# A change to a kernel

A Trainium2 kernel in Tile for eight cores. Each change is traced through the code before it is run; then its result is given, and at the end why.

## The inputs

From the reference program:

~~~python
kernel_name = 'mk_prb_d1_jaxref_r4_57c1df'
_drawn_inputs = setup_float32
def setup_float32(seed: int=0):
    np.random.seed(seed)
    _w = jnp.asarray
    def _L0_attn_setup():
        import jax, jax.numpy as jnp
        import numpy as np
        HEADS = 16
        DIM_HEAD = 64
        B, T, C = (4, 512, 256)
        def apply_rope(x):
            d = x.shape[-1]
            seq_len = x.shape[1]
            inv_freq = 1.0 / 10000.0 ** (jnp.arange(0, d, 2, dtype=jnp.float32) / d)
            pos = jnp.arange(seq_len, dtype=jnp.float32)
            ang = pos[:, None] * inv_freq[None, :]
            sin = jnp.sin(ang)[None]
            cos = jnp.cos(ang)[None]
            x1, x2 = (x[..., 0::2], x[..., 1::2])
            rot = jnp.stack([x1 * cos - x2 * sin, x1 * sin + x2 * cos], axis=-1)
            return rot.reshape(x.shape)
        key = jax.random.key(0)
        ks = jax.random.split(key, 6)
        inner = HEADS * DIM_HEAD
        w = 0.02
        return {'x': jax.random.normal(ks[0], (B, T, C), dtype=jnp.float32), 'Wq': jax.random.normal(ks[1], (C, inner), dtype=jnp.float32) * w, 'Wk': jax.random.normal(ks[2], (C, inner), dtype=jnp.float32) * w, 'Wv': jax.random.normal(ks[3], (C, inner), dtype=jnp.float32) * w, 'Wo': jax.random.normal(ks[4], (inner, C), dtype=jnp.float32) * w, 'bo': jnp.zeros((C,), dtype=jnp.float32)}
    _L0_attn_in = _L0_attn_setup()
    def _L0_ffn_setup():
        import jax, jax.numpy as jnp
        import numpy as np
        B, S, D, E, H, K = (64, 512, 256, 32, 1024, 8)
        key = jax.random.key(0)
        k0, k1, k2, k3 = jax.random.split(key, 4)
        x = jax.random.normal(k0, (B, S, D), jnp.float32)
        gate_w = jax.random.normal(k1, (E, D), jnp.float32) * (1.0 / np.sqrt(D))
        gate_b = jnp.zeros((E,), jnp.float32)
        w1 = jax.random.normal(k2, (E, D + 1, H), jnp.float32) * (1.0 / np.sqrt(D + 1))
        w2 = jax.random.normal(k3, (E, H + 1, D), jnp.float32) * (1.0 / np.sqrt(H + 1))
        return {'x': x, 'gate_w': gate_w, 'gate_b': gate_b, 'w1': w1, 'w2': w2}
    _L0_ffn_in = _L0_ffn_setup()
    _d = {'L0_attn_x': _L0_attn_in['x'], 'L0_attn_Wq': _L0_attn_in['Wq'], 'L0_attn_Wk': _L0_attn_in['Wk'], 'L0_attn_Wv': _L0_attn_in['Wv'], 'L0_attn_Wo': _L0_attn_in['Wo'], 'L0_attn_bo': _L0_attn_in['bo'], 'L0_ffn_gate_w': _L0_ffn_in['gate_w'], 'L0_ffn_gate_b': _L0_ffn_in['gate_b'], 'L0_ffn_w1': _L0_ffn_in['w1'], 'L0_ffn_w2': _L0_ffn_in['w2']}
    _x0 = _d['L0_attn_x']
    _d['L0_attn_x'] = jax.random.normal(jax.random.fold_in(jax.random.key(0), 1), (4, 1024, 256), dtype=_x0.dtype)
    del _x0
    return _d
def setup_float32(seed=0):
    import zlib
    import numpy as np
    out = dict(_drawn_inputs(seed))
    spreads = {'L0_attn_bo': (0.0, 0.1), 'L0_ffn_gate_b': (0.0, 0.1)}
    factors = {'L0_attn_Wq': 8.0, 'L0_attn_Wk': 8.0, 'L0_attn_Wv': 3.311, 'L0_attn_Wo': 3.303}
    for name, (base, spread) in spreads.items():
        noise = np.random.default_rng([zlib.crc32(name.encode()), seed]).standard_normal(out[name].shape)
        drawn = base * np.exp(spread * noise) if base else spread * noise
        out[name] = jnp.asarray(drawn.astype(out[name].dtype))
    for name, factor in factors.items():
        out[name] = (out[name] * factor).astype(out[name].dtype)
    return out
def setup_inputs():
    return {k: jnp.asarray(v).astype(jnp.bfloat16) for k, v in setup_float32(0).items()}
~~~

## The kernel

This version passes the check below. Lines that stand in the diff are not repeated here, as marked.

~~~python
# ... lines 1 to 3 stand in the diff
from concourse import mybir
from concourse.libnrt import get_dma_mask_from_physical, PhysicalAddress
from concourse.replica_groups import logical_to_physical_core_id
BF = mybir.dt.bfloat16
F32 = mybir.dt.float32
ALU = mybir.AluOpType
ACTF = mybir.ActivationFunctionType
def input_shard_spec():
    return {
        "L0_attn_x": (("core_a", "core_b"), None, None),
        "L0_attn_Wq": (None, "hbm"),
        "L0_attn_Wk": (None, "hbm"),
        "L0_attn_Wv": (None, "hbm"),
        "L0_attn_Wo": ("hbm", None),
        "L0_ffn_gate_w": ("hbm", None),
        "L0_ffn_gate_b": ("hbm",),
        "L0_ffn_w1": (("hbm", "core_a", "core_b"), None, None),
        "L0_ffn_w2": (("hbm", "core_a", "core_b"), None, None),
    }
def _bf16(a):
    import ml_dtypes
    return np.ascontiguousarray(a.astype(ml_dtypes.bfloat16))
def _tables():
    d = np.arange(128) % 64
    inv = 1.0 / 10000.0 ** ((2.0 * (d // 2)) / 64.0)
    ang = inv.astype(np.float32)[:, None] * np.arange(1024, dtype=np.float32)[None, :]
    sign = np.where(d % 2 == 0, -1.0, 1.0)[:, None]
    return _bf16(np.stack([np.cos(ang), np.sin(ang) * sign], axis=1))
def kernel(tc, ins, outs):
    nc = tc.nc
    x_d = ins["L0_attn_x"]
# ... lines 35 to 43 stand in the diff
        wpool = es.enter_context(tc.tile_pool(name="work", bufs=2))
# ... lines 45 to 58 stand in the diff
        wq = cpool.tile([128, 2, HD], BF, name="wq")
        wk = cpool.tile([128, 2, HD], BF, name="wk")
# ... lines 61 to 179 stand in the diff
                i = 2 * k + i2
                for h in range(2):
                    for j in range(i + 1):
                        o = j * 256 + (128 if (i2 == 1 and j <= 2 * k) else 0)
                        nc.tensor.matmul(pv[:, i2 * 2 + h, :], pt[:, h, o:o + 128], v_sb[:, j, 2 * p + h, :], start=(j == 0), stop=(j == i))
            nc.vector.reciprocal(out=rec[:, p, k, :].unsqueeze(2), in_=pv[:, :, 64:65])
            nc.vector.tensor_tensor(
                out=o_sb[:, 2 * k:2 * k + 2, 128 * p:128 * p + 128].rearrange("p i (h d) -> p i h d", h=2),
# ... lines 188 to 232 stand in the diff
                    nc.tensor.matmul(ps[:, c * 16:(c + 1) * 16], xn[:, t, c * 128:(c + 1) * 128], m_tok[:, t, :], start=(t == 0), stop=(t == NT - 1))
            for hh in range(2):
# ... lines 235 to 255 stand in the diff
            for c in range(2):
                for e in range(4):
                    o = (c * 4 + e) * 4
                    for k in range(8):
                        nc.tensor.matmul(ps[:, o:o + 4], w2[:, e, k, c * 128:(c + 1) * 128], hT[:, (k * 4 + e) * 4:(k * 4 + e) * 4 + 4], start=False, stop=(k == 7), skip_group_check=True)
            for hh in range(2):
# ... lines 262 to 302 stand in the diff
                    dst = logical_to_physical_core_id(base, node)
                    pa = PhysicalAddress.from_phys(dst, node_id=node)
                    cc.remote_dma(allp[:, k, me], part[:, 2 * k:2 * k + 2, :], remote_sem=sems[2 + k], pid=pa.pnc, routing_id=pa.rid,
                                  dma_engine_mask=get_dma_mask_from_physical(arm.pa.phys, dst))
                    if me == 0:
# ... lines 308 to 362 stand in the diff
~~~

## The check

Each version is built for the chip and then run in the instruction-level simulator with its race detector on. The run must end, and the outputs must be finite and agree with the reference within bounds. A version can fail by a data race, a semaphore race, a deadlock, NaN or inf, wrong values, a read of memory that it has not written, or a refusal by the build. The simulator fills memory that was never written with NaN and refuses most reads of bytes that still belong to an earlier tile. Tile gives a tile its slot at its first write; tiles of one tag take their slots in the order in which the code first writes them, while other ready work may be reordered; a deadlock over slots is found when the kernel is built.

## Change 1, to the kernel above

~~~diff
--- before.py
+++ after.py
@@ -1,3 +1,4 @@
+from contextlib import ExitStack
 import numpy as np
 import concourse.bass as bass
 import concourse.tile as tile
@@ -35,9 +36,9 @@
     out_d = outs[0]
     T, C, HD = 1024, 256, 512
     NT = 8
+    E = mybir.EngineType
     tab_d = nc.inline_tensor(_tables(), name="ropetab")
     id_d = nc.inline_tensor(_bf16(np.eye(128)), name="identm")
-    from contextlib import ExitStack
     es = ExitStack()
     with es:
         cpool = es.enter_context(tc.tile_pool(name="const", bufs=1))
@@ -45,14 +46,13 @@
         ptpool = es.enter_context(tc.tile_pool(name="pt", bufs=3))
         ps2 = es.enter_context(tc.tile_pool(name="ps2", bufs=3, space=bass.MemoryType.PSUM))
         ps1 = es.enter_context(tc.tile_pool(name="ps1", bufs=2, space=bass.MemoryType.PSUM))
-        def S2(dt=F32):
+        es.enter_context(tc.manual_schedule())
+        def S2():
             return ps2.tile([128, 2, 512], F32, tag="s", name="s")
         def S1():
             return ps1.tile([128, 512], F32, tag="m", name="m")
         def S1b():
             return ps1.tile([128, 1024], BF, tag="m", name="mb")
-        SP = mybir.EngineType.SP
-        es.enter_context(tc.manual_schedule(engines={SP}))
         x_sb = cpool.tile([128, NT, C], BF, name="x_sb")
         x_v = x_d[:, :, :].rearrange("o (t p) c -> p (o t) c", p=128)
         ident = cpool.tile([128, 128], BF, name="ident")
@@ -61,119 +61,147 @@
         wv = cpool.tile([128, 2, HD], BF, name="wv")
         tab = cpool.tile([128, 2, T], BF, name="tab")
         gw = cpool.tile([16, C], BF, name="gw")
-        gb = cpool.tile([16, 1], BF, name="gb")
-        bo_b = cpool.tile([128, C], BF, name="bo_b")
+        gb = cpool.tile([1, 16], BF, name="gb")
         wo = cpool.tile([128, 4, C], BF, name="wo")
         w1 = cpool.tile([128, 4, 2, 1024], BF, name="w1")
         w1b = cpool.tile([4, 1024], BF, name="w1b")
         w2 = cpool.tile([128, 4, 8, C], BF, name="w2")
         w2b = cpool.tile([4, C], BF, name="w2b")
-        def ldw(w, n):
-            return dict(out=w[:], in_=ins["L0_attn_" + n][:, :].rearrange("(c p) n -> p c n", p=128))
-        nc.sync.dma_start(out=x_sb[:, 0:2, :], in_=x_v[:, 0:2, :])
-        nc.scalar.dma_start(out=ident[:], in_=id_d[:, :])
-        nc.scalar.dma_start(**ldw(wq, "Wq"))
-        nc.sync.dma_start(out=x_sb[:, 2:4, :], in_=x_v[:, 2:4, :])
-        nc.sync.dma_start(**ldw(wk, "Wk"))
-        nc.scalar.dma_start(out=tab[:], in_=tab_d[:, :, :])
-        nc.sync.dma_start(**ldw(wv, "Wv"))
-        nc.sync.dma_start(out=x_sb[:, 4:8, :], in_=x_v[:, 4:8, :])
-        def load_late(g):
-            if g == 0:
-                nc.sync.dma_start(out=gw[:], in_=ins["L0_ffn_gate_w"][:, :])
-                nc.sync.dma_start(out=gb[:], in_=ins["L0_ffn_gate_b"][:].unsqueeze(1))
-                nc.sync.dma_start(out=bo_b[:], in_=ins["L0_attn_bo"][:].partition_broadcast(128))
-                nc.sync.dma_start(out=w1b[:], in_=ins["L0_ffn_w1"][:, 256, :])
-                nc.sync.dma_start(out=w2b[:], in_=ins["L0_ffn_w2"][:, 1024, :])
-            if g == 1:
-                nc.sync.dma_start(out=wo[:], in_=ins["L0_attn_Wo"][:, :].rearrange("(k p) n -> p k n", p=128))
-            for e in (2 * (g % 2), 2 * (g % 2) + 1):
-                if g < 2:
-                    nc.sync.dma_start(out=w1[:, e], in_=ins["L0_ffn_w1"][e, 0:256, :].rearrange("(c p) h -> p c h", p=128))
-                else:
-                    nc.sync.dma_start(out=w2[:, e], in_=ins["L0_ffn_w2"][e, 0:1024, :].rearrange("(k p) o -> p k o", p=128))
-        oneh = ident[0:4, 0:4].unsqueeze(2).to_broadcast([4, 4, 4])
         stats = cpool.tile([128, NT, 6], F32, name="stats")
         mv = cpool.tile([128, NT, 2], F32, name="mv")
         rstd = cpool.tile([128, NT], F32, name="rstd")
         nmr = cpool.tile([128, NT], F32, name="nmr")
         veps = cpool.tile([128, NT], F32, name="veps")
         mhalf = cpool.tile([128, 2], F32, name="mhalf")
-        nc.gpsimd.memset(mhalf[:], -0.5)
         xn = cpool.tile([128, NT, C], BF, name="xn")
         xnT = cpool.tile([128, 2, T], BF, name="xnT")
-        xb = cpool.tile([128, NT, C], F32, name="xb")
         qk = cpool.tile([128, 2, 4, T], BF, name="qk")
         v_sb = cpool.tile([128, NT, 8, 65], BF, name="v_sb")
-        nc.gpsimd.memset(v_sb[:, :, :, 64:65], 1.0)
-        def prep(k):
+        o_sb = cpool.tile([128, NT, HD], BF, name="o_sb")
+        rec = cpool.tile([128, 4, 4, 4], F32, name="rec")
+        mT = cpool.tile([128, T], BF, name="mT")
+        oT = cpool.tile([128, C], BF, name="oT")
+        m_tok = cpool.tile([128, NT, 16], BF, name="m_tok")
+        snd1 = cpool.tile([128, 8, 8], BF, name="snd1")
+        rcv1 = cpool.tile([128, 8, 8], BF, name="rcv1")
+        snd2 = cpool.tile([128, 8, 8], BF, name="snd2")
+        rcv2 = cpool.tile([128, 8, 8], BF, name="rcv2")
+        gwT = cpool.tile([128, 2, 16], BF, name="gwT")
+        ones1 = cpool.tile([1, 512], BF, name="ones1")
+        ex = cpool.tile([16, T], F32, name="ex")
+        rp = cpool.tile([16, T], F32, name="rp")
+        mx = cpool.tile([16, 8], F32, name="mx")
+        mxe = cpool.tile([16, 8], F32, name="mxe")
+        nmx = cpool.tile([16, 1], F32, name="nmx")
+        sm = cpool.tile([16, 1], F32, name="sm")
+        rs = cpool.tile([16, 1], F32, name="rs")
+        drs = cpool.tile([16, 16], BF, name="drs")
+        mt = cpool.tile([128, 2, 4, 4], BF, name="mt")
+        hT = cpool.tile([128, 128], BF, name="hT")
+        orv = cpool.tile([128, 2, 4, 4], BF, name="orv")
+        part = cpool.tile([128, NT, C], BF, name="part")
+        allp = cpool.tile([128, 4, 8, 2, C], BF, name="allp")
+        oneh = ident[0:4, 0:4].unsqueeze(2).to_broadcast([4, 4, 4])
+        o_v = out_d[:, :, :].rearrange("b (t p) c -> p b t c", p=128)
+        def ldw(w, n):
+            return dict(out=w[:], in_=ins["L0_attn_" + n][:, :].rearrange("(c p) n -> p c n", p=128))
+        def ld_tab(a, b, eng):
+            eng.dma_start(out=tab[:, :, a:b], in_=tab_d[:, :, a:b])
+        def ld_w1(e, c):
+            nc.sync.dma_start(out=w1[:, e, c], in_=ins["L0_ffn_w1"][e, c * 128:(c + 1) * 128, :])
+        def ld_w2(e, h):
+            nc.sync.dma_start(out=w2[:, e, 4 * h:4 * h + 4], in_=ins["L0_ffn_w2"][e, 512 * h:512 * h + 512, :].rearrange("(k p) o -> p k o", p=128))
+        def ln_a(k):
             sl = slice(2 * k, 2 * k + 2)
-            tk = slice(256 * k, 256 * k + 256)
             for t in (2 * k, 2 * k + 1):
                 nc.vector.bn_stats(out=stats[:, t, :], in_=x_sb[:, t, :])
             for t in (2 * k, 2 * k + 1):
                 nc.vector.bn_aggr(out=mv[:, t, :], in_=stats[:, t, :])
             nc.vector.tensor_scalar(out=veps[:, sl], in0=mv[:, sl, 1], scalar1=1e-5, scalar2=None, op0=ALU.add)
             nc.gpsimd.tensor_tensor(out=rstd[:, sl], in0=veps[:, sl], in1=mhalf[:], op=ALU.pow)
+        def ln_b(k, act=False):
+            sl = slice(2 * k, 2 * k + 2)
             nc.vector.scalar_tensor_tensor(out=nmr[:, sl], in0=mv[:, sl, 0], scalar=-1.0, in1=rstd[:, sl], op0=ALU.mult, op1=ALU.mult)
             for t in (2 * k, 2 * k + 1):
-                nc.vector.tensor_scalar(out=xn[:, t, :], in0=x_sb[:, t, :], scalar1=rstd[:, t:t + 1], scalar2=nmr[:, t:t + 1], op0=ALU.mult, op1=ALU.add)
+                if act and t % 2 == 1:
+                    nc.scalar.activation(out=xn[:, t, :], in_=x_sb[:, t, :], func=ACTF.Identity, scale=rstd[:, t:t + 1], bias=nmr[:, t:t + 1])
+                else:
+                    nc.vector.tensor_scalar(out=xn[:, t, :], in0=x_sb[:, t, :], scalar1=rstd[:, t:t + 1], scalar2=nmr[:, t:t + 1], op0=ALU.mult, op1=ALU.add)
+        def tr(k, act=False):
+            tk = slice(256 * k, 256 * k + 256)
             tp = S1b()
             for c in range(2):
                 for i2 in range(2):
                     o = (c * 2 + i2) * 128
                     nc.tensor.transpose(out=tp[:, o:o + 128], in_=xn[:, 2 * k + i2, c * 128:(c + 1) * 128], identity=ident[:])
-            nc.vector.tensor_copy(out=xnT[:, :, tk], in_=tp[:, 0:512].rearrange("p (c t) -> p c t", c=2))
-            for qi, w in enumerate((wq, wk)):
-                ps = S2()
-                pv = ps[:].rearrange("p a (b t) -> p (a b) t", b=2)
-                for p in range(4):
-                    for c in range(2):
-                        nc.tensor.matmul(pv[:, p, :], w[:, c, p * 128:(p + 1) * 128], xnT[:, c, tk], start=(c == 0), stop=(c == 1))
-                xt = wpool.tile([128, 4, 256], BF, tag="xt", name="xt")
-                nc.scalar.copy(out=xt[:], in_=pv)
-                xr = wpool.tile([128, 4, 256], BF, tag="xr", name="xr")
-                nc.sync.dma_start(out=xr[0::2], in_=xt[1::2])
-                nc.sync.dma_start(out=xr[1::2], in_=xt[0::2])
-                t1 = wpool.tile([128, 4, 256], BF, tag="t1", name="t1")
-                nc.vector.tensor_tensor(out=t1[:], in0=xt[:], in1=tab[:, 0, tk].unsqueeze(1).to_broadcast([128, 4, 256]), op=ALU.mult)
-                t2 = wpool.tile([128, 4, 256], BF, tag="t2", name="t2")
-                nc.vector.tensor_tensor(out=t2[:], in0=xr[:], in1=tab[:, 1, tk].unsqueeze(1).to_broadcast([128, 4, 256]), op=ALU.mult)
-                nc.vector.tensor_tensor(out=qk[:, qi, :, tk], in0=t1[:], in1=t2[:], op=ALU.add)
+            src = tp[:, 0:512].rearrange("p (c t) -> p c t", c=2)
+            if act:
+                nc.scalar.copy(out=xnT[:, :, tk], in_=src)
+            else:
+                nc.vector.tensor_copy(out=xnT[:, :, tk], in_=src)
+        st = {}
+        def pj_m(k, qi):
+            tk = slice(256 * k, 256 * k + 256)
+            w = (wq, wk)[qi]
+            ps = S2()
+            pv = ps[:].rearrange("p a (b t) -> p (a b) t", b=2)
+            for p in range(4):
+                for c in range(2):
+                    nc.tensor.matmul(pv[:, p, :], w[:, c, p * 128:(p + 1) * 128], xnT[:, c, tk], start=(c == 0), stop=(c == 1))
+            st["ps", k, qi] = pv
+        def pj_e(k, qi):
+            tk = slice(256 * k, 256 * k + 256)
+            xt = wpool.tile([128, 4, 256], BF, tag="xt", name="xt")
+            nc.scalar.copy(out=xt[:], in_=st["ps", k, qi])
+            xr = wpool.tile([128, 4, 256], BF, tag="xr", name="xr")
+            nc.sync.dma_start(out=xr[0::2], in_=xt[1::2])
+            nc.sync.dma_start(out=xr[1::2], in_=xt[0::2])
+            st["xt", k, qi] = xt
+            st["xr", k, qi] = xr
+        def rp_1(k, qi):
+            tk = slice(256 * k, 256 * k + 256)
+            t1 = wpool.tile([128, 4, 256], BF, tag="t1", name="t1")
+            nc.vector.tensor_tensor(out=t1[:], in0=st["xt", k, qi][:], in1=tab[:, 0, tk].unsqueeze(1).to_broadcast([128, 4, 256]), op=ALU.mult)
+            st["t1", k, qi] = t1
+        def rp_2(k, qi):
+            tk = slice(256 * k, 256 * k + 256)
+            t2 = wpool.tile([128, 4, 256], BF, tag="t2", name="t2")
+            nc.vector.tensor_tensor(out=t2[:], in0=st["xr", k, qi][:], in1=tab[:, 1, tk].unsqueeze(1).to_broadcast([128, 4, 256]), op=ALU.mult)
+            nc.vector.tensor_tensor(out=qk[:, qi, :, tk], in0=st["t1", k, qi][:], in1=t2[:], op=ALU.add)
+        def pv_m(k):
             ps = S2()
             for i2 in range(2):
                 t = 2 * k + i2
                 for c in range(2):
                     nc.tensor.matmul(ps[:, i2, :], xnT[:, c, t * 128:(t + 1) * 128], wv[:, c, :], start=(c == 0), stop=(c == 1))
-            nc.scalar.copy(out=v_sb[:, sl, :, 0:64], in_=ps[:].rearrange("p i (h d) -> p i h d", h=8))
-        def prep_res(k):
-            for t in (2 * k, 2 * k + 1):
-                nc.gpsimd.tensor_tensor(out=xb[:, t, :], in0=x_sb[:, t, :], in1=bo_b[:], op=ALU.add)
-        o_sb = cpool.tile([128, NT, HD], BF, name="o_sb")
-        rec = cpool.tile([128, 4, 4, 4], F32, name="rec")
-        def scores(k, p):
-            pt = ptpool.tile([128, 2, 1920], BF, tag="pt", name="pt")
-            for u in range(k + 1):
-                ps = S2()
-                for jj in range(2):
-                    j = 2 * u + jj
-                    q0 = 256 * k + (128 if j == 2 * k + 1 else 0)
-                    N = 256 * (k + 1) - q0
-                    for h in range(2):
-                        r = slice(64 * h, 64 * h + 64)
-                        nc.tensor.matmul(ps[:, h, jj * 256:jj * 256 + N], qk[r, 1, p, j * 128:(j + 1) * 128], qk[r, 0, p, q0:q0 + N], start=True, stop=True)
-                W = 512 if u < k else 384
-                nc.scalar.activation(out=pt[:, :, 512 * u:512 * u + W], in_=ps[:, :, 0:W], func=ACTF.Exp, scale=0.125)
-            b = 512 * k
-            for h in range(2):
-                dv = pt[:, h, b:b + 512].rearrange("p (j x) -> p j x", j=2)[:, :, 0:128] if k < 3 else None
-                if dv is None:
+            st["pv", k] = ps
+        def pv_e(k):
+            nc.scalar.copy(out=v_sb[:, 2 * k:2 * k + 2, :, 0:64], in_=st["pv", k][:].rearrange("p i (h d) -> p i h d", h=8))
+        units = [(k, p, u) for k in range(4) for p in range(4) for u in [k] + list(range(k))]
+        def s_mm(k, p, u):
+            ps = S2()
+            for jj in range(2):
+                j = 2 * u + jj
+                q0 = 256 * k + (128 if j == 2 * k + 1 else 0)
+                N = 256 * (k + 1) - q0
+                for h in range(2):
+                    r = slice(64 * h, 64 * h + 64)
+                    nc.tensor.matmul(ps[:, h, jj * 256:jj * 256 + N], qk[r, 1, p, j * 128:(j + 1) * 128], qk[r, 0, p, q0:q0 + N], start=True, stop=True)
+            st["s", k, p, u] = ps
+        def s_exp(k, p, u):
+            if u == k:
+                st["pt", k, p] = ptpool.tile([128, 2, 1920], BF, tag="pt", name="pt")
+            pt = st["pt", k, p]
+            W = 512 if u < k else 384
+            nc.scalar.activation(out=pt[:, :, 512 * u:512 * u + W], in_=st["s", k, p, u][:, :, 0:W], func=ACTF.Exp, scale=0.125)
+            if u == k:
+                b = 512 * k
+                for h in range(2):
                     for jj in range(2):
-                        nc.gpsimd.affine_select(out=pt[:, h, b + 256 * jj:b + 256 * jj + 128], in_=pt[:, h, b + 256 * jj:b + 256 * jj + 128], pattern=[[1, 128]], compare_op=ALU.is_ge, fill=0.0, base=0, channel_multiplier=-1)
-                else:
-                    nc.gpsimd.affine_select(out=dv, in_=dv, pattern=[[0, 2], [1, 128]], compare_op=ALU.is_ge, fill=0.0, base=0, channel_multiplier=-1)
-            return pt
-        def av(k, p, pt):
+                        o = b + 256 * jj
+                        nc.gpsimd.affine_select(out=pt[:, h, o:o + 128], in_=pt[:, h, o:o + 128], pattern=[[1, 128]], compare_op=ALU.is_ge, fill=0.0, base=0, channel_multiplier=-1)
+        def av(k, p):
+            pt = st["pt", k, p]
             ps = S1()
             pv = ps[:, 0:260].rearrange("p (n d) -> p n d", n=4)
             for i2 in range(2):
@@ -188,45 +216,35 @@
                 in0=pv[:, :, 0:64].rearrange("p (i h) d -> p i h d", i=2),
                 in1=rec[:, p, k, :].rearrange("p (i h) -> p i h", i=2).unsqueeze(3).to_broadcast([128, 2, 2, 64]),
                 op=ALU.mult)
-        mT = cpool.tile([128, T], BF, name="mT")
-        oT = cpool.tile([128, C], BF, name="oT")
-        nc.gpsimd.memset(mT[:], 0.0)
-        nc.gpsimd.memset(oT[:], 0.0)
-        m_tok = cpool.tile([128, NT, 16], BF, name="m_tok")
-        snd1 = cpool.tile([128, 8, 8], BF, name="snd1")
-        rcv1 = cpool.tile([128, 8, 8], BF, name="rcv1")
-        snd2 = cpool.tile([128, 8, 8], BF, name="snd2")
-        rcv2 = cpool.tile([128, 8, 8], BF, name="rcv2")
-        def routing():
-            gwT = cpool.tile([128, 2, 16], BF, name="gwT")
+        def rt_gw():
             tp = S1b()
             for c in range(2):
                 nc.tensor.transpose(out=tp[:, c * 16:(c + 1) * 16], in_=gw[:, c * 128:(c + 1) * 128], identity=ident[0:16, 0:16])
             nc.vector.tensor_copy(out=gwT[:].rearrange("p c e -> p (c e)"), in_=tp[:, 0:32])
-            gbf = cpool.tile([16, 1], F32, name="gbf")
-            nc.vector.tensor_copy(out=gbf[:], in_=gb[:])
-            rt = cpool.tile([16, 3, T], F32, name="rt")
-            lg, ex, rp, sel = rt[:, 0, :], rt[:, 1, :], rt[:, 2, :], rt[:, 2, :]
+        def rt_log():
             ps = S2()
             for n in range(2):
                 for c in range(2):
-                    nc.tensor.matmul(ps[0:16, n, :], gwT[:, c, :], xnT[:, c, n * 512:(n + 1) * 512], start=(c == 0), stop=(c == 1))
-            nc.scalar.activation(out=lg.rearrange("p (a b) -> p a b", a=2), in_=ps[0:16, :, :], func=ACTF.Identity, bias=gbf[:])
-            mx = cpool.tile([16, 8], F32, name="mx")
-            nc.vector.max(out=mx[:], in_=lg)
-            nmx = cpool.tile([16, 1], F32, name="nmx")
+                    nc.tensor.matmul(ps[0:16, n, :], gwT[:, c, :], xnT[:, c, n * 512:(n + 1) * 512], start=(c == 0), stop=False)
+                nc.tensor.matmul(ps[0:16, n, :], gb[:], ones1[:], start=False, stop=True)
+            st["lg"] = ps
+            nc.vector.max(out=mx[:], in_=ps[0:16, :, :].rearrange("p a b -> p (a b)"))
             nc.vector.tensor_scalar(out=nmx[:], in0=mx[:, 0:1], scalar1=-1.0, scalar2=None, op0=ALU.mult)
-            sm = cpool.tile([16, 1], F32, name="sm")
-            nc.scalar.activation(out=ex, in_=lg, func=ACTF.Exp, bias=nmx[:], accum_out=sm[:])
-            nc.vector.match_replace(out=rp, in_to_replace=mx[:], in_values=lg, imm_value=-3.0e38)
-            nc.vector.tensor_tensor(out=sel, in0=lg, in1=rp, op=ALU.not_equal)
-            rs = cpool.tile([16, 1], F32, name="rs")
+        def rt_exp():
+            nc.scalar.activation(out=ex[:].rearrange("p (a b) -> p a b", a=2), in_=st["lg"][0:16, :, :], func=ACTF.Exp, bias=nmx[:], accum_out=sm[:])
+            nc.scalar.activation(out=mxe[:], in_=mx[:], func=ACTF.Exp, bias=nmx[:])
+        def rt_sel():
+            nc.vector.match_replace(out=rp[:], in_to_replace=mxe[:], in_values=ex[:], imm_value=0.0)
             nc.vector.reciprocal(out=rs[:], in_=sm[:])
-            nc.vector.scalar_tensor_tensor(out=mT[0:16, :], in0=ex, scalar=rs[:], in1=sel, op0=ALU.mult, op1=ALU.mult)
+            nc.vector.tensor_scalar(out=drs[:], in0=ident[0:16, 0:16], scalar1=rs[:], scalar2=None, op0=ALU.mult)
+        def rt_sub():
+            nc.vector.tensor_tensor(out=mT[0:16, :], in0=ex[:], in1=rp[:], op=ALU.subtract)
+        def rt_tok():
             ps = S1()
             for t in range(NT):
-                nc.tensor.matmul(ps[:, t * 16:(t + 1) * 16], mT[:, t * 128:(t + 1) * 128], ident[:, 0:16], start=True, stop=True)
+                nc.tensor.matmul(ps[:, t * 16:(t + 1) * 16], mT[0:16, t * 128:(t + 1) * 128], drs[:], start=True, stop=True)
             nc.vector.tensor_copy(out=m_tok[:].rearrange("p t e -> p (t e)"), in_=ps[:, 0:128])
+        def rt_mrg():
             ps = S1()
             for c in range(2):
                 for t in range(NT):
@@ -235,21 +253,24 @@
                 nc.vector.tensor_copy(
                     out=snd1[:].rearrange("p (b s) (c e) -> p b s c e", s=2, c=2)[:, :, hh],
                     in_=ps[:, 0:32].rearrange("p (c b e) -> p b c e", c=2, b=4))
-        def ffn(hh_v, cc, sem2):
-            mt = cpool.tile([128, 2, 4, 4], BF, name="mt")
+        def ffn_in():
             nc.vector.tensor_copy(
                 out=mt[:].rearrange("p c e b -> p b c e").unsqueeze(2),
                 in_=rcv1[:].rearrange("p (b s) (c e) -> p b s c e", s=2, c=2)[:, :, bass.ds(hh_v, 1)])
-            ps = S1()
+        def ffn_1(e):
+            if e == 0:
+                st["h"] = S2()
+            ps = st["h"][:, 0, :]
+            if e == 0:
+                for k in range(8):
+                    nc.tensor.matmul(ps[:, k * 16:(k + 1) * 16], w1b[:, k * 128:(k + 1) * 128], oneh, start=True, stop=False, skip_group_check=True)
             for k in range(8):
-                nc.tensor.matmul(ps[:, k * 16:(k + 1) * 16], w1b[:, k * 128:(k + 1) * 128], oneh, start=True, stop=False, skip_group_check=True)
-            for e in range(4):
-                for k in range(8):
-                    o = (k * 4 + e) * 4
-                    for c in range(2):
-                        nc.tensor.matmul(ps[:, o:o + 4], w1[:, e, c, k * 128:(k + 1) * 128], mt[:, c, e, :], start=False, stop=(c == 1), skip_group_check=True)
-            hT = cpool.tile([128, 128], BF, name="hT")
-            nc.scalar.activation(out=hT[:], in_=ps[:, 0:128], func=ACTF.Gelu)
+                o = (k * 4 + e) * 4
+                for c in range(2):
+                    nc.tensor.matmul(ps[:, o:o + 4], w1[:, e, c, k * 128:(k + 1) * 128], mt[:, c, e, :], start=False, stop=(c == 1), skip_group_check=True)
+        def ffn_g():
+            nc.scalar.activation(out=hT[:], in_=st["h"][:, 0, 0:128], func=ACTF.Gelu)
+        def ffn_2():
             ps = S1()
             for c in range(2):
                 nc.tensor.matmul(ps[:, c * 16:(c + 1) * 16], w2b[:, c * 128:(c + 1) * 128], oneh, start=True, stop=False, skip_group_check=True)
@@ -262,41 +283,61 @@
                 nc.vector.tensor_copy(
                     out=snd2[:].rearrange("p (b s) (c e) -> p b s c e", s=2, c=2)[:, :, hh],
                     in_=ps[:, 0:32].rearrange("p (c e b) -> p b c e", c=2, e=4))
-        def ffn_back(hh_v):
-            orv = cpool.tile([128, 2, 4, 4], BF, name="orv")
+        def ffn_back():
             nc.vector.tensor_copy(
                 out=orv[:].rearrange("p c b e -> p b c e").unsqueeze(2),
                 in_=rcv2[:].rearrange("p (b s) (c e) -> p b s c e", s=2, c=2)[:, :, bass.ds(hh_v, 1)])
             tp = S1b()
             for c in range(2):
                 nc.tensor.transpose(out=tp[0:16, c * 128:(c + 1) * 128], in_=orv[:, c].rearrange("p b e -> p (b e)"), identity=ident[:])
-            nc.vector.tensor_copy(out=oT[0:16, :], in_=tp[0:16, 0:256])
-        part = cpool.tile([128, NT, C], BF, name="part")
-        def finish_tile(i, last=False):
+            nc.vector.tensor_scalar(out=oT[0:16, :], in0=tp[0:16, 0:256], scalar1=rs[:], scalar2=None, op0=ALU.mult)
+        def ft(i):
             tp = S1b()
             for p in range(4):
                 nc.tensor.transpose(out=tp[:, p * 128:(p + 1) * 128], in_=o_sb[:, i, p * 128:(p + 1) * 128], identity=ident[:])
-            ot = wpool.tile([128, 4, 128], BF, tag="ot", name="ot")
-            if last and i % 2 == 1:
-                nc.scalar.copy(out=ot[:].rearrange("p k q -> p (k q)"), in_=tp[:, 0:512])
-            else:
-                nc.vector.tensor_copy(out=ot[:].rearrange("p k q -> p (k q)"), in_=tp[:, 0:512])
-            ps = S2() if last else S1()
-            pv = ps[:, 0, 0:C] if last else ps[:, 0:C]
-            for p in range(4):
-                nc.tensor.matmul(pv, ot[:, p, :], wo[:, p, :], start=(p == 0), stop=False)
-            nc.tensor.matmul(pv, mT[:, i * 128:(i + 1) * 128], oT[:], start=False, stop=True)
-            nc.vector.scalar_tensor_tensor(out=part[:, i, :], in0=xb[:, i, :], scalar=0.5, in1=pv, op0=ALU.mult, op1=ALU.add)
-        allp = cpool.tile([128, 4, 8, 2, C], BF, name="allp")
-        pid = nc.vector.partition_id()
-        hh_v = nc.vector.snap(pid % 2)
-        o_v = out_d[:, :, :].rearrange("b (t p) c -> p b t c", p=128)
+            ot = wpool.tile([128, 4, 128], BF, tag="ot", name="ot", bufs=4)
+            nc.vector.tensor_copy(out=ot[:].rearrange("p k q -> p (k q)"), in_=tp[:, 0:512])
+            st["ot", i] = ot
+        def psum_out(i, pv, ps_, first, last):
+            if first:
+                nc.tensor.matmul(pv, mT[:, i * 128:(i + 1) * 128], oT[:], start=True, stop=False, skip_group_check=True)
+            for n, (w_, p) in enumerate(ps_):
+                nc.tensor.matmul(pv, w_, wo[:, p, :], start=False, stop=(last and n == len(ps_) - 1), skip_group_check=True)
+        def fw(i):
+            pv = S1()[:, 0:C]
+            psum_out(i, pv, [(st["ot", i][:, p, :], p) for p in range(4)], True, True)
+            nc.vector.scalar_tensor_tensor(out=part[:, i, :], in0=x_sb[:, i, :], scalar=0.5, in1=pv, op0=ALU.mult, op1=ALU.add)
+        def last_t():
+            tp = S1b()
+            for i2 in range(2):
+                for p in range(3):
+                    nc.tensor.transpose(out=tp[:, (i2 * 3 + p) * 128:(i2 * 3 + p + 1) * 128], in_=o_sb[:, 6 + i2, p * 128:(p + 1) * 128], identity=ident[:])
+            ot = wpool.tile([128, 2, 3, 128], BF, tag="otl", name="otl", bufs=1)
+            nc.vector.tensor_copy(out=ot[:].rearrange("p i k q -> p (i k q)"), in_=tp[:, 0:768])
+            st["otl"] = ot
+        def last_w():
+            st["acc"] = S2()
+            for i2 in range(2):
+                psum_out(6 + i2, st["acc"][:, i2, 0:C], [(st["otl"][:, i2, p, :], p) for p in range(3)], True, False)
+        def last_end():
+            tp = S1b()
+            ot = wpool.tile([128, 2, 128], BF, tag="ote", name="ote", bufs=1)
+            for i2 in range(2):
+                nc.tensor.transpose(out=tp[:, i2 * 128:(i2 + 1) * 128], in_=o_sb[:, 6 + i2, 384:512], identity=ident[:])
+            nc.vector.tensor_copy(out=ot[:].rearrange("p i q -> p (i q)"), in_=tp[:, 0:256])
+            for i2 in range(2):
+                psum_out(6 + i2, st["acc"][:, i2, 0:C], [(ot[:, i2, :], 3)], False, True)
+                nc.vector.scalar_tensor_tensor(out=part[:, 6 + i2, :], in0=x_sb[:, 6 + i2, :], scalar=0.5, in1=st["acc"][:, i2, 0:C], op0=ALU.mult, op1=ALU.add)
         with tc.collective(replica_groups=[list(range(8))], shared_outs=[rcv1[:], rcv2[:], allp[:]], sems=6) as cc:
             sems = cc.sems
-            def finish(k):
-                for i in (2 * k, 2 * k + 1):
-                    finish_tile(i, last=(k == 3))
-                for arm in tc.SwitchCoreId([mybir.EngineType.Pool], n=256):
+            def a2a_1():
+                cc.remote_dma_broadcast_einops(rcv1[:], snd1[:], remote_sem=sems[0], rearrange="R p S f -> S p R f")
+                cc.wait_inc(sems[0], 16, acquire=[rcv1[:]])
+            def a2a_2():
+                cc.remote_dma_broadcast_einops(rcv2[:], snd2[:], remote_sem=sems[1], rearrange="R p S f -> S p R f")
+                cc.wait_inc(sems[1], 16, acquire=[rcv2[:]])
+            def send(k):
+                for arm in tc.SwitchCoreId([E.Pool], n=256):
                     me = arm.logical % 8
                     base = arm.logical - me
                     node = arm.node_id_4
@@ -308,55 +349,106 @@
                         tot = sum(get_dma_mask_from_physical(logical_to_physical_core_id(base + r, node), dst).bit_count() for r in range(8))
                         cc.wait_inc(sems[2 + k], tot, acquire=[allp[:, k]])
             def collect(k):
-                E = mybir.EngineType
-                for arm in tc.SwitchCoreId([E.DVE, E.SP, E.Activation], n=256):
+                engs = [E.DVE, E.SP] + ([E.Activation] if k == 3 else [])
+                av_ = allp[:, k].rearrange("p (b s) t c -> p b s t c", s=2)
+                for arm in tc.SwitchCoreId(engs, n=256):
                     if arm.logical % 8 == 0:
                         fo = wpool.tile([128, 4, 2, C], BF, tag="fo", name="fo")
-                        av_ = allp[:, k].rearrange("p (b s) t c -> p b s t c", s=2)
-                        nc.vector.tensor_tensor(out=fo[:], in0=av_[:, :, 0], in1=av_[:, :, 1], op=ALU.add)
                         for t2 in range(2):
-                            (nc.sync if t2 == 0 else nc.scalar).dma_start(out=o_v[:, :, 2 * k + t2, :], in_=fo[:, :, t2, :])
-            prev = [None]
-            def attn(k):
-                for p in range(4):
-                    pt = scores(k, p)
-                    if prev[0] is not None:
-                        av(*prev[0])
-                    prev[0] = (k, p, pt)
-            prep(0)
-            prep(1)
-            load_late(0)
-            attn(0)
-            prep(2)
-            load_late(1)
-            attn(1)
-            prep(3)
-            load_late(2)
-            load_late(3)
-            routing()
-            cc.remote_dma_broadcast_einops(rcv1[:], snd1[:], remote_sem=sems[0], rearrange="R p S f -> S p R f")
-            attn(2)
-            for k in range(4):
-                prep_res(k)
-            cc.wait_inc(sems[0], 16, acquire=[rcv1[:]])
-            ffn(hh_v, cc, sems[1])
-            cc.remote_dma_broadcast_einops(rcv2[:], snd2[:], remote_sem=sems[1], rearrange="R p S f -> S p R f")
-            for p in range(2):
-                pt = scores(3, p)
-                av(*prev[0])
-                prev[0] = (3, p, pt)
-            cc.wait_inc(sems[1], 16, acquire=[rcv2[:]])
-            ffn_back(hh_v)
-            finish(0)
-            finish(1)
-            for p in range(2, 4):
-                pt = scores(3, p)
-                av(*prev[0])
-                prev[0] = (3, p, pt)
-            finish(2)
-            collect(0)
-            collect(1)
-            av(*prev[0])
-            finish(3)
-            collect(2)
+                            nc.vector.tensor_tensor(out=fo[:, :, t2], in0=av_[:, :, 0, t2], in1=av_[:, :, 1, t2], op=ALU.add)
+                            eng = nc.scalar if k == 3 and t2 == 1 else nc.sync
+                            eng.dma_start(out=o_v[:, :, 2 * k + t2, :], in_=fo[:, :, t2, :])
+            nc.sync.dma_start(out=x_sb[:, 0:2, :], in_=x_v[:, 0:2, :])
+            nc.scalar.dma_start(out=ident[:], in_=id_d[:, :])
+            nc.scalar.dma_start(**ldw(wq, "Wq"))
+            nc.sync.dma_start(**ldw(wk, "Wk"))
+            nc.scalar.dma_start(out=x_sb[:, 2:4, :], in_=x_v[:, 2:4, :])
+            ld_tab(0, 256, nc.sync)
+            nc.sync.dma_start(**ldw(wv, "Wv"))
+            ld_tab(256, 1024, nc.scalar)
+            nc.sync.dma_start(out=x_sb[:, 4:8, :], in_=x_v[:, 4:8, :])
+            nc.gpsimd.memset(mhalf[:], -0.5)
+            pid = nc.vector.partition_id()
+            hh_v = nc.vector.snap(pid % 2)
+            ln_a(0)
+            ln_b(0, act=True)
+            nc.gpsimd.memset(v_sb[:, :, :, 64:65], 1.0)
+            nc.gpsimd.memset(ones1[:], 1.0)
+            ln_a(1)
+            tr(0, act=True)
+            pj_m(0, 0)
+            pj_e(0, 0)
+            ln_b(1, act=True)
+            pj_m(0, 1)
+            pj_e(0, 1)
+            tr(1, act=True)
+            rp_1(0, 0)
+            rp_1(0, 1)
+            pv_m(0)
+            pv_e(0)
+            pj_m(1, 0)
+            pj_e(1, 0)
+            rp_2(0, 0)
+            pj_m(1, 1)
+            pj_e(1, 1)
+            rp_2(0, 1)
+            nc.gpsimd.memset(mT[:], 0.0)
+            nc.gpsimd.memset(oT[:], 0.0)
+            nc.gpsimd.memset(mT[32:33, :], 0.5)
+            nc.sync.dma_start(out=gw[:], in_=ins["L0_ffn_gate_w"][:, :])
+            nc.sync.dma_start(out=gb[:], in_=ins["L0_ffn_gate_b"][:].unsqueeze(0))
+            nc.sync.dma_start(out=oT[32:33, :], in_=ins["L0_attn_bo"][:].unsqueeze(0))
+            def ld_bias():
+                nc.sync.dma_start(out=w1b[:], in_=ins["L0_ffn_w1"][:, 256, :])
+                nc.sync.dma_start(out=w2b[:], in_=ins["L0_ffn_w2"][:, 1024, :])
+                nc.sync.dma_start(out=wo[:], in_=ins["L0_attn_Wo"][:, :].rearrange("(k p) n -> p k n", p=128))
+            plan = {
+                0: [(rp_1, 1, 0), (pv_m, 1), (rp_2, 1, 0)],
+                1: [(pv_e, 1), (rp_1, 1, 1), (rp_2, 1, 1)],
+                2: [(ln_a, 2)],
+                3: [(ln_b, 2), (tr, 2), (ld_w1, 0, 0)],
+                4: [(pj_m, 2, 0), (ld_w1, 0, 1)],
+                5: [(pj_e, 2, 0), (pj_m, 2, 1), (ln_a, 3)],
+                6: [(pj_e, 2, 1), (rp_1, 2, 0), (ld_w1, 1, 0), (pv_m, 2), (ln_b, 3)],
+                7: [(pv_e, 2), (rp_2, 2, 0), (tr, 3), (ld_w1, 1, 1)],
+                8: [(rp_1, 2, 1), (rp_2, 2, 1), (pj_m, 3, 0), (ld_w1, 2, 0)],
+                9: [(pj_e, 3, 0), (pj_m, 3, 1), (rt_gw,)],
+                10: [(pj_e, 3, 1), (rp_1, 3, 0), (ld_w1, 2, 1), (pv_m, 3)],
+                11: [(pv_e, 3), (rt_log,), (ld_w1, 3, 0)],
+                12: [(rt_exp,), (rp_2, 3, 0), (rp_1, 3, 1), (ld_w1, 3, 1)],
+                13: [(rt_sel,), (ld_w2, 0, 0), (ld_w2, 0, 1)],
+                14: [(rt_sub,), (ld_w2, 1, 0), (ld_w2, 1, 1)],
+                15: [(rp_2, 3, 1), (rt_tok,), (ld_w2, 2, 0), (ld_w2, 2, 1)],
+                16: [(rt_mrg,), (a2a_1,), (ld_w2, 3, 0), (ld_w2, 3, 1), (ld_bias,)],
+                20: [(ffn_in,), (ffn_1, 0)],
+                21: [(ffn_1, 1)],
+                22: [(ffn_1, 2)],
+                23: [(ffn_1, 3)],
+                24: [(ffn_g,)],
+                25: [(ffn_2,), (a2a_2,)],
+                30: [(ffn_back,)],
+                31: [(ft, 0)],
+                32: [(ft, 1), (fw, 0)],
+                33: [(ft, 2), (fw, 1), (send, 0)],
+                34: [(ft, 3), (fw, 2)],
+                35: [(ft, 4), (fw, 3), (send, 1)],
+                36: [(ft, 5), (fw, 4)],
+                37: [(fw, 5), (send, 2), (collect, 0)],
+                38: [(last_t,), (collect, 1)],
+                39: [(last_w,), (collect, 2)],
+            }
+            n = len(units)
+            s_mm(*units[0])
+            s_mm(*units[1])
+            for i in range(n):
+                if i + 2 < n:
+                    s_mm(*units[i + 2])
+                s_exp(*units[i])
+                if i > 0 and units[i - 1][:2] != units[i][:2]:
+                    av(*units[i - 1][:2])
+                for f, *args in plan.get(i, []):
+                    f(*args)
+            av(3, 3)
+            last_end()
+            send(3)
             collect(3)
~~~

### Trace

1. Hunks in order.
 - Setup: import moved, `E` added, `tc.manual_schedule()` now names no engine set.
 - Buffers: `gb` becomes [1,16]; `bo_b`, `xb`, `rt` go; `ones1`, `mxe`, `drs`, `ex`, `rp` arrive; const tiles are hoisted.
 - Projection and attention: `prep`/`scores` split into `ln_*`, `tr`, `pj_*`, `rp_*`, `pv_*`, `s_mm`, `s_exp`. Tags `s`, `m`, `xt`, `xr`, `t1`, `t2`, `pt`.
 - Routing: bias by matmul, selection on exponentials, `rs` applied later.
 - FFN: `ffn` split, its accumulator in an `s` tile over several steps.
 - Finish: bias through row 32 of `mT`/`oT`; `ot` gets 4 slots; `otl`, `ote` added; tiles 6 and 7 keep `acc` open.
 - Exchange: `a2a_*` wait directly after sending; `send`, `collect` split; `plan` table.

2. Units: 4+8+12+16 = 40, k=0 at 0–3, k=1 at 4–11, k=2 at 12–23, k=3 at 24–39. `s_mm(units[4])` comes at i=2, and `rp_2(1,1)` in plan[1]. Unit 12 is multiplied at i=10; `rp_2(2,0)` is in 7, `rp_2(2,1)` in 8. Unit 24 at i=22; `rp_2(3,1)` in 15. For V: `av(1,0)` at i=6 after `pv_e(1)` in 1; `av(2,0)` at 15 after 7; `av(3,0)` at 28 after 11. Every read has its producer earlier in the code.

3. PSUM: three `s` slots of two banks, two `m` slots of one, 8 banks. Can a held `s` tile block PE for ever? At i=0, `s_mm` holds units 0, 1, 2; `pv_m(1)` takes unit 0's slot after `s_exp(0)`. At i=1, `s_mm(units[3])` needs unit 1's slot, whose release is `s_exp(1)`, later in the code but on ScalarE and dependent only on finished matmuls. PE waits and ScalarE proceeds.

4. Middle trip, i=10: `s_mm(units[12])` finds units 10, 11 and pj(3,1) live and waits for `s_exp(10)`; then `pj_e(3,1)` frees one for `pv_m(3)`. At 11, unit 13 waits for `s_exp(11)`; `pv_e(3)` then frees one for `rt_log`. At 21–24 `st["h"]` leaves two slots: `s_mm(i+2)` waits for `s_exp(i)`. That exp opens a `pt` slot only at a new (k,p), and the `av` three pairs back was already issued. At 39 `acc` follows the last exp. No cycle.

5. Work slots of `xt`, `xr`, `t1`, `t2`: two each. Writing xr(1,0) needs xr(0,0) released by `rp_2(0,0)`, which comes one line after `pj_e(1,0)`. Does that close a loop? The SP DMA waits on VectorE; `rp_2(0,0)` needs t1(0,0) and xr(0,0), both produced earlier, and nothing behind the blocked DMA. Later, xr(2,0) at step 5 follows `rp_2(1,0)` at 0; xr(3,0) at 9 follows `rp_2(2,0)` at 7; xr(3,1) at 10 follows `rp_2(2,1)` at 8. No cycle here.

6. `s_exp`: u=k comes first and creates `pt`, with W=384 at offset 512k; the masks cover b and b+256, each 128 wide. For k=3 the end is 1536+384 = 1920, the tile's width. The `av` offsets, `j * 256` plus 128 only for `j <= 2 * k`, stay inside written bytes.

7. Routing. `gb` [1,16] and `ones1` [1,512] give K=1, output [16,512], closing each bank's group; `ones1` is memset and `gb` loaded before step 11. `max` reads 1024 fp32 values from PSUM on VectorE, its only tensor input. `nmx` orders ScalarE's read of those banks after it. `ex` and `mxe` use the same Exp and bias on equal fp32 values: does `match_replace` hit? ScalarE evaluates per element from a table, so equal inputs give equal results; eight entries become 0. `ex - rp` is then ex at the chosen tokens and 0 elsewhere.

8. Is `rs` lost? `drs` is ident times `rs`; `m_tok` = mT^T·drs carries it. The return path puts `scalar1=rs[:]` on `oT[0:16, :]`, so mT·oT carries it once. `rs` in bf16 adds one rounding of about 0.4%, comparable to that of `mT`.

9. Output bias. `mT` is zeroed, then `mT[32:33]` is 0.5, then rows 0–15 are overwritten at step 14. `oT` is zeroed, then row 32 is loaded with `bo` by DMA. Row 32 contributes 0.5·bo per core; `scalar=0.5` with `x_sb` contributes 0.5·x. This equals the old 0.5·(x+bo). All other rows are zero, so no NaN enters K=128.

10. FFN. The `w1b` matmuls with `start=True` repeat over one bank, which under the Trainium skill's PSUM page clears bits across that whole bank. Does the change alter this? The order within the bank (eight bias matmuls, then e=0..3) is as before; interleaved PE work goes to other tiles' banks, so the result is the passing code's. `w1b`, `w2b`, `wo` load in plan[16], used from 20, 25 and 32. `w1` is complete at 12, `w2` at 16.

11. Finish. `ft(5)` at 36 follows `av(2,3)` at 24; `fw(0..5)` each follow their `ft`; at most two `ot` tiles are live. `last_t` at 38 reads heads of p=0..2; `av(3,2)` is issued at 36. 768 bf16 columns fit 2 KiB. `acc[:, 0]` and `acc[:, 1]` lie in different banks, so the second `start=True` does not touch the first; `last_end` adds with `start=False`, and its transposes use an `m` bank. The sums survive.

12. Exchange. Each core sends `snd1` before its own wait at step 16, and the send needs nothing queued behind that wait. The same holds for `a2a_2`. `send(0)` follows `fw(1)`, `send(1)` follows `fw(3)`, `send(2)` follows `fw(5)`, `send(3)` follows `last_end`. Sems 0, 1, 2+k each have one wait, counts 16 and `tot` unchanged. Core 0's wait in `send(k)` depends on other cores, none of which waits for core 0's later work.

13. `collect(k)` reads `allp[:, k]` after its acquire. For k<3 only `nc.sync` issues, matching the list without Activation; for k=3 `nc.scalar` is used and listed. Third `fo` waits for the first one's SP DMAs, which need no later VectorE work.

14. Space shrinks: `xb` 8192 bytes and `rt` 12288 leave, `ex` and `rp` add 8192, `ot`/`otl`/`ote` about 4 KiB.

15. Operands: ScalarE Identity takes fp32 [128,1] scale and bias; each VectorE instruction has at most one PSUM input; GpSimd touches SBUF only. `hh_v` is assigned before `ffn_in` runs.

16. No fault was found. The riskiest new access is matching `mxe` against `ex`, closed by the same function and `bias=nmx[:]` on copied values. Second is full manual order with held `s` tiles, closed by `s_exp(i)` never depending on a later PE instruction. A pass is forecast, with residual doubt about the builder's handling of all-engine manual order.

Verdict before the run: it passes the check (chance of passing: 82 in 100).

### Result

The version passed the check.

## Why change 1 passed

A near version read memory that it had not written, or went out of bounds:

~~~text
concourse.bass_interp.WorkerFailure: Worker process crashed during simulation: 1 (exit code 1), 2 (exit code 1), 3 (exit code 1), 4 (exit code 1), 5 (exit code 1), 6 (exit code 1), 7 (exit code 1), 8 (exit code 1)
Worker 1 raised RuntimeError: Attempt to read data for sbuf tensor qk_132 (id: 27) accessed memory that's uninitialized
(The other workers' errors are in this exception's `raised`, and on stderr.)
~~~

From that version to this one:

~~~diff
--- before.py
+++ after.py
@@ -404,7 +404,7 @@
                 nc.sync.dma_start(out=wo[:], in_=ins["L0_attn_Wo"][:, :].rearrange("(k p) n -> p k n", p=128))
             plan = {
-                0: [(rp_1, 1, 0), (pv_m, 1)],
-                1: [(pv_e, 1), (rp_2, 1, 0), (rp_1, 1, 1)],
-                2: [(rp_2, 1, 1), (ln_a, 2)],
+                0: [(rp_1, 1, 0), (pv_m, 1), (rp_2, 1, 0)],
+                1: [(pv_e, 1), (rp_1, 1, 1), (rp_2, 1, 1)],
+                2: [(ln_a, 2)],
                 3: [(ln_b, 2), (tr, 2), (ld_w1, 0, 0)],
                 4: [(pj_m, 2, 0), (ld_w1, 0, 1)],
~~~

The easiest place to break is the rotated `qk` for the second token block (k=1). The loop calls `s_mm(*units[i + 2])` at the top of trip i, ahead of that trip's `plan` entries. Unit 4, (1, 0, 1), is the first of k=1, so its scores are emitted at the head of i=2 and read `qk` columns 256 to 511 for both Q and K. Those columns are written only by `rp_2(1, 0)` and `rp_2(1, 1)`.

Here the calls stand in entries 0 and 1, the second in `1: [(pv_e, 1), (rp_1, 1, 1), (rp_2, 1, 1)]`, so both precede the read.

The near version had `2: [(rp_2, 1, 1), (ln_a, 2)]`: the K half was written after unit 4's matmuls in the code. The dependency that Tile derives for a read like this one can only point to a write earlier in the code, so the matmul's K read had none to wait for, and the run reported that `qk_132` "accessed memory that's uninitialized". The message names the tensor, not the read. Unit 4's K read is the only one that the differing lines put ahead of its write: `rp_2(1, 0)` stood in entry 1 in the near version and so still preceded it. The rule follows from the code's order and the message.

Block 1 has a margin of one trip; the later blocks have more: `rp_2(2, 1)` in entry 8 before i=10, `rp_2(3, 1)` in entry 15 before i=22.

On a chip. No chip run of this version is shown, and a pass in the simulator leaves that open.

The trace in hindsight. The forecast was right. Step 2 decided it: it places unit 4's matmuls at i=2 and `rp_2(1,1)` in entry 1.

Step 12 is false where "Each core sends `snd1` before its own wait" treats the wait as something executed: `cc.wait_inc` by default only declares a count and holds no engine; later uses of `rcv1`, `rcv2` or `allp` wait. Its no-deadlock result stands.

Step 14's "`ot`/`otl`/`ote` about 4 KiB" holds, read as growth: `ot` goes from 2 to 4 slots of 1024 bytes, `otl` adds 1536 and `ote` 512, so 4096 bytes of growth (6144 in total).

The pass settles step 16's doubt about the builder's manual order.

To carry over. When a manually ordered loop emits a consumer ahead of its trip (here `s_mm(*units[i + 2])`), check for each block's first unit that every producer call stands in an earlier trip's entry, not in the trip that emits the read.
